# A change to a kernel

A Trainium2 kernel in raw Bass. Each change is traced through the code before it is run; then its result is given, and at the end why.

## The inputs

From the reference program:

~~~python
kernel_name = 'mk_decoder_preln_d1_seqx_r8_0a7ec4'
~~~

The reference program's inputs, by name, type and shape:

~~~text
x: float32 [8, 256, 256]
ctx_2048: float32 [8, 64, 256]
mask_1xSxS2_ff0: float32 [1, 256, 64]
L0_attn_W_in: float32 [8512, 256]
L0_attn_conv_w: float32 [4352, 1, 4]
L0_attn_conv_b: float32 [4352]
L0_attn_dt_bias: float32 [64]
L0_attn_A_log: float32 [64]
L0_attn_D_param: float32 [64]
L0_attn_norm_w: float32 [4096]
L0_attn_W_out: float32 [256, 4096]
L0_xattn_Wq: float32 [256, 2048]
L0_xattn_bq: float32 [2048]
L0_xattn_Wk: float32 [256, 512]
L0_xattn_bk: float32 [512]
L0_xattn_Wv: float32 [256, 512]
L0_xattn_bv: float32 [512]
L0_xattn_Wo: float32 [2048, 256]
L0_xattn_qn_w: float32 [128]
L0_xattn_kn_w: float32 [128]
L0_ffn_w_router: float32 [8, 256]
L0_ffn_wg: float32 [8, 640, 256]
L0_ffn_wu: float32 [8, 640, 256]
L0_ffn_wd: float32 [8, 256, 640]
L0_ffn_sg: float32 [2, 640, 256]
L0_ffn_su: float32 [2, 640, 256]
L0_ffn_sd: float32 [2, 256, 640]
~~~

## The kernel

This version passes the check below. Parts that the changes do not touch are left out, as marked.

~~~python
from contextlib import ExitStack
import concourse.bass as bass
from concourse import mybir
F32 = mybir.dt.float32
F32R = mybir.dt.float32r
I32 = mybir.dt.int32
U32 = mybir.dt.uint32
ALU = mybir.AluOpType
ACT = mybir.ActivationFunctionType
AX_X = mybir.AxisListType.X
P = 128
HID = 256
# ... lines 13 to 17 left out
TPG = TG // P
# ... lines 19 to 23 left out
        dve.bn_stats(st[:, n, :], x_of(t)).then_inc(ln_stats, 1)
    dve.wait_ge(ln_stats, stats_before + len(tiles))
    for n, t in enumerate(tiles):
        last = dve.bn_aggr(mv[:, n, :], st[:, n, :])
    last.then_inc(ln_aggr, 1)
LOG1P = (0.999999995286271, -0.4999990240751432, 0.3332996201155487, -0.24954129513611, 0.19675918024936162,
         -0.15305531407386763, 0.10603551345611961, -0.05695851244285219, 0.01985091841566344, -0.0032439045008046856)
def rank_steps(dve, then, score, earlier, above, tied, first, both):
    shape = [P, score.shape[1], score.shape[2], score.shape[2]]
    mine = score.unsqueeze(3).broadcast_to(shape)
    other = score.unsqueeze(2).broadcast_to(shape)
    then(dve.tensor_tensor(above, other, mine, ALU.is_gt))
    then(dve.tensor_tensor(tied, other, mine, ALU.is_equal))
    then(dve.tensor_tensor(tied, tied, earlier.unsqueeze(1).broadcast_to(shape), ALU.mult))
    then(dve.tensor_tensor(above, above, tied, ALU.add))
    then(dve.tensor_reduce(both, above, AX_X, ALU.add))
    then(dve.tensor_scalar(first[:, 0], both, 0.5, None, ALU.is_lt))
    then(dve.tensor_scalar(both, both, 1.5, None, ALU.is_lt))
    return dve.tensor_tensor(first[:, 1], both, first[:, 0], ALU.subtract)
def mamba_phase(nc, xres, ident, raw, banks, scratch, tiny, xT, next_loads, keys, split, x, w_xz, w_bc, w_dt, conv_w, conv_b, dt_bias, a_log, d_param, norm_w,
                w_out):
    xT_hi, xT_lo = xT
    ctx_T, wk, ctx_loaded, k_ready = keys
    wq_raw, wq_loaded, wq_copied, wq_split = split
    NCT = w_xz.shape[1]
    HD = 64
    HPT = P // HD
    NH = NCT * HPT
    CB = 2
    SEQ = 256
    BG = TG // SEQ
    TAPS = conv_w.shape[-1]
    CONV = TAPS - 1
    EPS = 1e-5
    N = NG * NCT
    XZ = 2 * KK * P
# ... lines 60 to 66 stand in the diff
        def sb(name, shape, dt=F32):
            return ctx.enter_context(nc.sbuf_tensor("m_" + name, shape, dt))
        def sem(name):
            s = ctx.enter_context(nc.semaphore("m_" + name))
            numbers.append(s.num)
            return s
        a_dram = nc.dram_tensor("a_by_head", [NG, NH, TG], F32, kind="Internal").ap()
        w_dram = nc.dram_tensor("w_split", [NCT, P, 4 * KK * P], F32, kind="Internal").ap()
        neg_half = tiny[:, 0:NT]
        d_ch = tiny[:, NT:NT + NCT]
        cb = tiny[:, NT + NCT:NT + NCT + conv_b.shape[1]]
        cw = sb("cw", [P, conv_w.shape[1], TAPS])
        won = sb("won", [P, NCT, HID])
        ones = sb("ones", [P, 1])
        cb_diag = sb("cb_diag", [P, 2 * BG, 2 * P])
        cb_off = sb("cb_off", [P, 2 * BG, P])
        dt = sb("dt", [P, 2 * TPG, NH])
        cum = sb("cum", [P, 2 * TPG, NH])
        wbc_hi = sb("wbc_hi", [P, KK, CB * P], F32R)
        wbc_lo = sb("wbc_lo", [P, KK, CB * P], F32R)
        wdt_hl = sb("wdt_hl", [P, KK, 2, NH], F32R)
        fold = sb("fold", [P, NH])
        dtb = sb("dtb", [P, NH])
        neg_a = sb("neg_a", [P, NH])
        nw = sb("nw", [P, NCT])
        upto = sb("upto", [P, P])
        neg_after = sb("neg_after", [P, P])
        mask = sb("mask", [P, 2 * P])
        st = sb("st", [P, NT, 6])
        mv = sb("mv", [P, NT, 2])
        rstd = sb("rstd", [P, NT])
        wxz = [sb(f"wxz{u}", [P, 2, 2, KK, P], F32R)[:] for u in range(3)]
        a_all = [sb(f"a_all{u}", [P, HPT, TG])[:] for u in range(3)]
        mat = sb("mat", [P, 3, 3 * HPT * BG * P])
        xc = sb("xc", [P, 2, TG])
        xs = sb("xs", [P, 2, TG])
        zs = sb("zs", [P, 2, TG])
        xdt = sb("xdt", [P, TPG, P])
        gy = sb("gy", [P, 2, TG])
        gT = sb("gT", [P, 2, TG])
        g_sq = sb("g_sq", [P, 2, TG])
        g_sum = sb("g_sum", [P, 2, TG])
        r_out = sb("r_out", [P, TPG])
        w_raw = raw[:, 0:RING * XZ].rearrange("p (r m) -> p r m", r=RING)
        late = raw[:, RING * XZ:]
        wbc = late[:, 0:KK * CB * P].rearrange("p (k c) -> p k c", k=KK)
        bxc = late[:, 0:CB * TG].rearrange("p (i t) -> p i t", i=CB)
        dtT = late[:, CB * TG:(CB + 1) * TG]
        aT = late[:, (CB + 1) * TG:(CB + 1) * TG + SEQ]
        t_u = late[:, (CB + 1) * TG + SEQ:(CB + 2) * TG].rearrange("p (t h) -> p t h", t=TPG)
        flat = scratch.rearrange("p t c -> p (t c)")
        bcT = flat[:, 0:CB * TG].rearrange("p (i t) -> p i t", i=CB)
        xn = flat[:, CB * TG:3 * CB * TG].rearrange("p (n c) -> p n c", n=EARLY)
        bps = flat[:, 2 * CB * TG:3 * CB * TG].rearrange("p (i t) -> p i t", i=CB)
        thz = flat[:, 6 * TG:7 * TG]
        t_z = flat[:, 7 * TG:7 * TG + SEQ].rearrange("p (t h) -> p t h", t=TPG)
        wdt = flat[:, 7 * TG + SEQ:7 * TG + SEQ + KK * NH].rearrange("p (k h) -> p k h", k=KK)
        def pb(name, banks=1):
            return ctx.enter_context(nc.psum_tensor("m_" + name, [P, banks * TG], F32))
        shared = [banks[:, b * TG:(b + 1) * TG] for b in range(4)]
        ps_x, ps_z, ps_t = shared[0:2], shared[2], shared[3]
        ps_y, ps_s = pb("ps_y"), pb("ps_s")
        ps_out = pb("ps_out", 2)
        x_loaded = [sem(f"x_loaded{g}") for g in range(NG)]
        wdt_loaded, wbc_loaded, small_loaded, late_loaded = (
            sem(n) for n in ("wdt_loaded", "wbc_loaded", "small_loaded", "late_loaded"))
        wo_loaded = [sem(f"wo_loaded{i}") for i in range(2)]
        raw_loaded = [sem(f"raw_loaded{u}") for u in range(RING)]
        w_stored = [sem(f"w_stored{u}") for u in range(3)]
        w_hi_act, w_hi_pool, w_lo_done, a_stored = (
# ... lines 137 to 144 stand in the diff
            sem(n) for n in ("dtT_ready", "dtT_done", "dt_ready", "dt_step", "dt_exp", "a_exp", "a_neg", "dA_done"))
        cum_ready, cum_done, aT_ready, aT_done = (
            sem(n) for n in ("cum_ready", "cum_done", "aT_ready", "aT_done"))
        halved, bc_ready, bc_scaled, bc_copied, bc_conv, bc_tanh, bc_done = (
            sem(n) for n in ("halved", "bc_ready", "bc_scaled", "bc_copied", "bc_conv", "bc_tanh", "bc_done"))
        cb_ready, cb_done = sem("cb_ready"), sem("cb_done")
        (x_ready, z_ready, t_ready, y_ready, out_ready, sum_ready) = (
            sem(n) for n in ("x_ready", "z_ready", "t_ready", "y_ready", "out_ready", "sum_ready"))
        (x_scaled, gap_done, exp_done, x_tanh, z_tanh, g_squared) = (
            sem(n) for n in ("x_scaled", "gap_done", "exp_done", "x_tanh", "z_tanh", "g_squared"))
        mat_off = sem("mat_off")
        (conv_step, x_silu, z_silu, xdt_done, mat_done, gy_done, g_done, sum_mean, x_added) = (
            sem(n) for n in ("conv_step", "x_silu", "z_silu", "xdt_done", "mat_done", "gy_done", "g_done",
                             "sum_mean", "x_added"))
        (g_summed, r_veps, r_done) = (sem(n) for n in ("g_summed", "r_veps", "r_done"))
        w_loaded, a_loaded = ([sem(f"{n}{u}") for u in range(3)] for n in ("w_loaded", "a_loaded"))
        def batches(ap):
            return ap.rearrange("p (b t) -> p b t", b=BG)
        def tile_bank(n):
            if n >= EARLY:
                return ps_s[:, n % 2 * HID:(n % 2 + 1) * HID]
            return (ps_out[:, 0:HID], ps_out[:, TG:TG + HID], ps_t[:, 0:HID], ps_x[1][:, 0:HID])[n % 4]
        def tile_whole(n):
            return n + 1 if n < EARLY else n // 2 * 2 + 2
        def bc_bank(h, i):
            if h > 0:
                return ps_s[:, :]
            return (ps_y[:, :], ps_z[:, :])[i]
        def bc_taps(h, i):
            if h > 0:
                return bps[:, i, :]
            return (ps_y[:, :], ps_z[:, :])[i]
        def kept(h):
            return slice(h % 2 * TPG, (h % 2 + 1) * TPG)
        def xn_slot(n):
            return n if n < EARLY else n % TPG
        def diagonal(u):
            return mat[:, u, 0:2 * HPT * BG * P].rearrange("p (h c) -> p h c", h=HPT)
        def beside(u):
            return mat[:, u, 2 * HPT * BG * P:].rearrange("p (h c) -> p h c", h=HPT)
        def first_rows(u, h, b):
            at = (h * BG + b) * 2 * P
            pair = mat[:, u, at:].rearrange("p (j t) -> p j t", t=P)
            step = (2 * HPT * BG * P + (h * BG + b) * P - at) // P
            return pair[:, 0:step + 1:step, :]
        def later_rows(u, h, b):
            at = (h * BG + b) * 2 * P + P
            return mat[:, u, at:at + P]
        block = ctx.enter_context(nc.Block())
        @block.sync
        def _(sp):
            x_t = x.rearrange("b (n p) c -> p (b n) c", p=P)
            def x_load(g):
                ts = slice(g * TPG, (g + 1) * TPG)
                sp.dma_start(xres[:, ts, :], x_t[:, ts, :]).then_inc(x_loaded[g], 16)
# ... lines 200 to 206 stand in the diff
                sp.dma_start(w_dram[c], wxz[c % 3].rearrange("p s w k m -> p (s w k m)").bitcast(F32))\
                    .then_inc(w_stored[c % 3], 16)
                if c + RING < NCT:
                    raw_load(c + RING)
            def w_load(n):
                sp.wait_ge(z_ready, n - 2)
                if n == NCT:
                    for u in range(3):
                        sp.wait_ge(w_stored[u], 16 * ((NCT - u + 2) // 3))
                sp.dma_start(wxz[n % 3].rearrange("p s w k m -> p (s w k m)").bitcast(F32), w_dram[n % NCT])\
                    .then_inc(w_loaded[n % 3], 16)
            def a_store(h):
                sp.wait_ge(aT_done, h + 1)
                for i in range(2):
                    sp.dma_start(a_dram[h].rearrange("h (r i t) -> i h r t", i=2, t=P)[i],
                                 aT[i * NH:(i + 1) * NH, :].rearrange("h (r t) -> h r t", t=P))\
                        .then_inc(a_stored, 16)
            def a_load(n):
                g, c, u = n // NCT, n % NCT, n % 3
                if n >= 3:
                    sp.wait_ge(gap_done, HPT * (n - 2))
                if c == 0:
                    sp.wait_ge(a_stored, 32 * (g + 1))
                row = a_dram[g, c * HPT:(c + 1) * HPT, :].rearrange("h t -> (h t)")
                sp.dma_start(a_all[u].rearrange("p h t -> p (h t)"), row.partition_broadcast(P))\
                    .then_inc(a_loaded[u], 16)
            x_load(0)
            x_load(1)
            sp.dma_start(wdt[:], w_dt).then_inc(wdt_loaded, 16)
            sp.dma_start(wbc[:], w_bc).then_inc(wbc_loaded, 16)
            for dst, src in ((cw[:], conv_w), (cb[:], conv_b), (dtb[:], dt_bias.partition_broadcast(P)),
                             (neg_a[:], a_log.partition_broadcast(P))):
                sp.dma_start(dst, src).then_inc(small_loaded, 16)
            for c in range(RING):
                raw_load(c)
            wo_load(0)
# ... lines 243 to 255 stand in the diff
                if k + 5 < N:
                    a_load(k + 5)
                if AHEAD <= k + 4 < NCT:
                    w_store(k + 4)
                elif NCT <= k + 4 < N:
                    w_load(k + 4)
                if j == 24 and 0 <= g < NG - 1:
                    a_store(g + 1)
                if k == (NG - 1) * NCT + 2:
                    sp.wait_ge(w_lo_done, NCT)
                    sp.wait_ge(a_stored, 32 * NG)
                    sp.wait_ge(cb_done, BG * NG)
                    for dst, src, loaded in next_loads:
                        sp.dma_start(dst, src).then_inc(loaded, 16)
        @block.gpsimd
        def _(pool):
            def consts():
                pool.memset(neg_half[:], -0.5).then_inc(consts_done, 1)
                pool.memset(ones[:], 1.0).then_inc(consts_done, 1)
                pool.memset(upto[:], 1.0).then_inc(consts_done, 1)
                pool.memset(neg_after[:], -1.0).then_inc(consts_done, 1)
                pool.memset(mask[:], 1.0).then_inc(consts_done, 1)
                pool.tensor_tensor(fold[:], ident[:, 0:NH], ident[:, NH:P], ALU.add).then_inc(fold_done, 1)
                pool.wait_ge(consts_done, 5)
                for tri in (upto[:], mask[:, 0:P], mask[:, P:2 * P]):
                    pool.affine_select(out=tri, in_=tri, compare_op=ALU.is_ge, fill=0.0, base=0,
                                       pattern=[[1, P]], channel_multiplier=-1).then_inc(consts_done, 1)
                pool.affine_select(out=neg_after[:], in_=neg_after[:], compare_op=ALU.is_gt, fill=0.0, base=0,
                                   pattern=[[-1, P]], channel_multiplier=1).then_inc(consts_done, 1)
            def ln_root(g):
                ts = slice(g * TPG, (g + 1) * TPG)
                pool.wait_ge(ln_aggr, g + 1)
                pool.tensor_scalar(rstd[:, ts], mv[:, ts, 1], EPS, 0.0, ALU.add, ALU.add).then_inc(ln_veps, 1)
                pool.wait_ge(ln_veps, g + 1)
                pool.tensor_tensor(rstd[:, ts], rstd[:, ts], neg_half[:, ts], ALU.pow).then_inc(ln_rstd, 1)
            def normalise(n):
                pool.wait_ge(ln_rstd, n // TPG + 1)
                pool.wait_ge(xT_ready, n - TPG - (TPG if n < EARLY + TPG else 0) + 1)
                pool.tensor_scalar(xn[:, xn_slot(n), :], xres[:, n, :], mv[:, n, 0:1], rstd[:, n:n + 1],
                                   ALU.subtract, ALU.mult).then_inc(normed_late, 1)
            def small_low():
                pool.wait_ge(small_hi, 2)
                pool.tensor_tensor(wdt_hl[:, :, 1, :], wdt[:], wdt_hl[:, :, 0, :].bitcast(F32), ALU.subtract)\
                    .then_inc(small_lo, 1)
                pool.tensor_tensor(wbc_lo[:], wbc[:], wbc_hi[:].bitcast(F32), ALU.subtract).then_inc(small_lo, 1)
            def part(c, s):
                return wxz[c % 3][:, s].rearrange("p w k m -> p (w k m)")
            def w_high(c):
                pool.wait_ge(raw_loaded[c % RING], 16 * (c // RING + 1))
                pool.wait_ge(z_ready, c - 2)
                pool.wait_ge(w_stored[c % 3], 16 * (c // 3))
                pool.tensor_copy(part(c, 0), w_raw[:, c % RING]).then_inc(w_hi_pool, 1)
            def w_low(c):
                if c < AHEAD:
                    pool.wait_ge(w_hi_act, c + 1)
                else:
# ... lines 312 to 322 stand in the diff
                pool.wait_ge(cb_done, (n // NCT + 1) * BG)
                pool.tensor_tensor(off, off, cb_off[:, g * BG:(g + 1) * BG, :].rearrange("p b t -> p (b t)").unsqueeze(1)
                                   .broadcast_to([P, HPT, BG * P]), ALU.mult).then_inc(mat_off, 1)
            def product(n):
                pool.wait_ge(gy_done, n + 1)
                pool.wait_ge(z_silu, n + 1)
                if n >= 2:
                    pool.wait_ge(out_ready, n - 1)
                    pool.wait_ge(g_squared, n - 1)
                pool.tensor_tensor(gT[:, n % 2, :], gy[:, n % 2, :], zs[:, n % 2, :], ALU.mult).then_inc(g_done, 1)
            def add_square(n):
                g, c = n // NCT, n % NCT
                pool.wait_ge(g_squared, n + 1)
                if c == 0:
                    if g >= 2:
                        pool.wait_ge(sum_ready, g - 1)
                    pool.tensor_copy(g_sum[:, g % 2, :], g_sq[:, n % 2, :]).then_inc(g_summed, 1)
                else:
                    pool.wait_ge(g_summed, n)
                    pool.tensor_tensor(g_sum[:, g % 2, :], g_sum[:, g % 2, :], g_sq[:, n % 2, :], ALU.add)\
                        .then_inc(g_summed, 1)
            def root(g):
                pool.wait_ge(sum_mean, g + 1)
                pool.tensor_scalar(r_out[:], r_out[:], 4 * EPS, 0.0, ALU.add, ALU.add).then_inc(r_veps, 1)
                pool.wait_ge(r_veps, g + 1)
                pool.tensor_tensor(r_out[:], r_out[:], neg_half[:, 0:TPG], ALU.pow).then_inc(r_done, 1)
            consts()
            ln_root(0)
            ln_root(1)
            small_low()
            for c in range(AHEAD):
                w_low(c)
            w_high(AHEAD)
            w_low(AHEAD)
            matrices_off(0)
            for n in range(N):
                g, j = n // NCT, n % NCT
                if j == 1 and n > 1:
                    root(g - 1)
                if n + 1 < N:
                    pool.wait_ge(mat_done, n + 2)
# ... lines 364 to 380 stand in the diff
                    if 7 <= j < 7 + TPG:
                        normalise((g + 2) * TPG + j - 7)
            root(NG - 1)
        @block.scalar
        def _(act):
            def xT_high(n):
                act.wait_ge(xT_ready, tile_whole(n))
                act.activation(xT_hi[:, :, n * P:(n + 1) * P], tile_bank(n).rearrange("p (k t) -> p k t", k=KK),
                               ACT.Copy).then_inc(xT_hi_done, 1)
            def dtT_copy(h):
                act.wait_ge(dtT_ready, h + 1)
                if h >= 1:
                    act.wait_ge(dt_ready, h)
                act.activation(dtT[:], ps_s[:, :], ACT.Copy).then_inc(dtT_done, 1)
            def soft_exp(h):
                act.wait_ge(dt_step, SOFT * h + 2)
                act.activation(t_u[:], t_u[:], ACT.Exp).then_inc(dt_exp, 1)
            def aT_copy(h):
                act.wait_ge(aT_ready, h + 1)
                if h >= 1:
                    act.wait_ge(a_stored, 32 * h)
                act.activation(aT[:], ps_s[:, 0:SEQ], ACT.Copy).then_inc(aT_done, 1)
            def bc_scale(h, i):
                m = h * CB + i
                act.wait_ge(bc_ready, m + 1)
                if h >= 1:
                    act.wait_ge(bc_done, m - CB + 1)
                act.activation(bxc[:, i, :], bc_bank(h, i), ACT.Identity, bias=cb[:, NCT + i:NCT + i + 1],
                               scale=cw[:, NCT + i, TAPS - 1:TAPS]).then_inc(bc_scaled, 1)
            def bc_copy(h, i):
                act.activation(bps[:, i, :], bc_bank(h, i), ACT.Copy).then_inc(bc_copied, 1)
            def bc_tanh_of(h, i):
                act.wait_ge(bc_conv, (h * CB + i + 1) * CONV)
                act.activation(bc_taps(h, i), bxc[:, i, :], ACT.Tanh).then_inc(bc_tanh, 1)
            def w_high(c):
                act.wait_ge(raw_loaded[c % RING], 16)
# ... lines 417 to 423 stand in the diff
                if n >= 2:
                    act.wait_ge(x_silu, n - 1)
                act.activation(xc[:, n % 2, :], ps_x[n % 2][:, :], ACT.Identity, bias=cb[:, c:c + 1],
                               scale=cw[:, c, TAPS - 1:TAPS]).then_inc(x_scaled, 1)
            def gaps(n, h):
                g, c, u = n // NCT, n % NCT, n % 3
                if h == 0:
                    act.wait_ge(a_loaded[u], 16 * (n // 3 + 1))
                    if c == 0:
                        act.wait_ge(cum_done, g + 1)
                    if n >= 3:
                        act.wait_ge(y_ready, n - 2)
                head = c * HPT + h
                for b in range(BG):
                    t = g % 2 * TPG + 2 * b
                    act.activation(first_rows(u, h, b),
                                   a_all[u][:, h, b * SEQ:(b + 1) * SEQ].rearrange("p (j t) -> p j t", t=P),
                                   ACT.Relu, bias=cum[:, t, head:head + 1], scale=-1.0)
                    last = act.activation(later_rows(u, h, b), a_all[u][:, h, b * SEQ + P:(b + 1) * SEQ],
                                          ACT.Relu, bias=cum[:, t + 1, head:head + 1], scale=-1.0)
                last.then_inc(gap_done, 1)
            def decays(n):
                act.wait_ge(gap_done, HPT * (n + 1))
                act.activation(mat[:, n % 3], mat[:, n % 3], ACT.Exp, scale=-1.0).then_inc(exp_done, 1)
            def square(n):
                act.wait_ge(g_done, n + 1)
                if n >= 2:
                    act.wait_ge(g_summed, n - 1)
                act.activation(g_sq[:, n % 2, :], gT[:, n % 2, :], ACT.Square).then_inc(g_squared, 1)
            def tanh_x(n):
                act.wait_ge(conv_step, (n + 1) * CONV)
                act.activation(ps_x[n % 2][:, :], xc[:, n % 2, :], ACT.Tanh).then_inc(x_tanh, 1)
            def tanh_z(n):
                act.wait_ge(z_ready, n + 1)
                if n >= 1:
                    act.wait_ge(z_silu, n)
                act.activation(thz, ps_z[:, :], ACT.Tanh, scale=0.5).then_inc(z_tanh, 1)
            def wq_high():
                act.wait_ge(wq_loaded, 16)
                act.wait_ge(z_ready, N)
                for k in range(KK):
                    act.activation(xT_hi[:, k, :], wq_raw[:, k, :], ACT.Copy).then_inc(wq_copied, 1)
            def prepare_next(n):
                h, j = n // NCT + 1, n % NCT
                if j == 3:
                    bc_scale(h, 0)
                if j == 4:
                    bc_copy(h, 0)
                if j == 6:
                    bc_scale(h, 1)
                if j == 7:
                    bc_copy(h, 1)
                if j == 8:
                    bc_tanh_of(h, 0)
                if j == 9:
                    dtT_copy(h)
                if j == 11:
                    bc_tanh_of(h, 1)
                if j == 13:
                    soft_exp(h)
                if j in (14, 28) and h + 1 < NG:
                    for n in range(2):
                        xT_high((h + 1) * TPG + n + (2 if j == 28 else 0))
                if j == 24:
                    aT_copy(h)
            act.wait_ge(wdt_loaded, 16)
# ... lines 490 to 499 stand in the diff
            act.wait_ge(small_lo, 2)
            bc_scale(0, 0)
            soft_exp(0)
            w_high(1)
            bc_scale(0, 1)
            for n in range(TPG, EARLY):
                xT_high(n)
            w_high(2)
# ... lines 508 to 523 stand in the diff
            tanh_x(0)
            decays(0)
            tanh_z(0)
            scale_x(1)
            gaps(1, 0)
            gaps(1, 1)
            tanh_x(1)
            decays(1)
            tanh_z(1)
# ... lines 533 to 538 stand in the diff
                if n + 2 < N:
                    gaps(n + 2, 0)
                if n + 2 < N:
                    gaps(n + 2, 1)
                if n + 1 < N:
                    tanh_x(n + 1)
                if n == N - 1:
                    wq_high()
                if n >= 1:
                    square(n - 1)
                if n + 1 < N:
                    tanh_z(n + 1)
                if n < N - NCT:
                    prepare_next(n)
                if n + 2 < N:
                    decays(n + 2)
            square(N - 1)
        @block.vector
        def _(dve):
            def tile_stats(n):
                if n % TPG == 0:
                    dve.wait_ge(x_loaded[n // TPG], 16)
                dve.bn_stats(st[:, n, :], xres[:, n, :]).then_inc(ln_stats, 1)
            def tile_aggr(g):
                dve.wait_ge(ln_stats, (g + 1) * TPG)
                for n in range(g * TPG, (g + 1) * TPG):
                    last = dve.bn_aggr(mv[:, n, :], st[:, n, :])
                last.then_inc(ln_aggr, 1)
            def normalise(n):
                dve.wait_ge(ln_rstd, n // TPG + 1)
                dve.tensor_scalar(xn[:, xn_slot(n), :], xres[:, n, :], mv[:, n, 0:1], rstd[:, n:n + 1],
                                  ALU.subtract, ALU.mult).then_inc(normed, 1)
            def xT_low(n):
                dve.wait_ge(xT_hi_done, tile_whole(n))
                ts = slice(n * P, (n + 1) * P)
                dve.tensor_tensor(xT_lo[:, :, ts], tile_bank(n).rearrange("p (k t) -> p k t", k=KK),
# ... lines 575 to 607 left out
            def bc_taps_of(h, i, k):
# ... lines 609 to 611 left out
                elif k == 1:
# ... lines 613 to 641 left out
            def matrices(n):
# ... lines 643 to 646 left out
                dve.tensor_tensor(diag, diag, cb_diag[:, g * BG:(g + 1) * BG, :].rearrange("p b t -> p (b t)").unsqueeze(1)
                                  .broadcast_to([P, HPT, BG * 2 * P]), ALU.mult).then_inc(mat_done, 1)
# ... lines 649 to 658 left out
            def x_times_dt(n):
                g, c = n // NCT, n % NCT
                dve.wait_ge(t_ready, n + 1)
                dve.tensor_tensor(xdt[:].rearrange("p t (h d) -> p t h d", h=HPT),
                                  ps_t[:, :].rearrange("p (t h d) -> p t h d", t=TPG, h=HPT),
                                  dt[:, kept(g), c * HPT:(c + 1) * HPT].unsqueeze(3)
                                  .broadcast_to([P, TPG, HPT, HD]), ALU.mult).then_inc(xdt_done, 1)
            def gate(n):
                c = n % NCT
                dve.wait_ge(y_ready, n + 1)
                if n == 0:
                    dve.wait_ge(late_loaded, 16 * (1 + HPT))
# ... lines 671 to 778 left out
            def wq_low(k, half):
                cols = slice(half * TOK // 2, (half + 1) * TOK // 2)
# ... lines 781 to 791 left out
        def _(pe):
# ... lines 793 to 804 left out
            def dt_proj(h):
                pe.wait_ge(xT_lo_done, (h + 1) * TPG)
                if h == 0:
                    pe.wait_ge(small_lo, 1)
                else:
                    pe.wait_ge(bc_copied, h * CB)
                ts = slice(h * TG, (h + 1) * TG)
# ... lines 812 to 841 left out
            def bc(h, i):
                if h == 0:
                    pe.wait_ge(small_lo, 2)
                elif i == 0:
# ... lines 846 to 852 left out
                ts, cols = slice(h * TG, (h + 1) * TG), slice(i * P, (i + 1) * P)
# ... lines 854 to 858 left out
            def c_times_b(h, b):
# ... lines 860 to 865 left out
                elif h == 0:
                    pe.wait_ge(aT_done, 1)
                elif h + 1 < NG:
# ... lines 869 to 877 left out
            def project(n, which, ps, ready):
                ts, u = slice(n // NCT * TG, (n // NCT + 1) * TG), n % 3
# ... lines 880 to 884 left out
            def x_proj(n):
# ... lines 886 to 888 left out
                    pe.wait_ge(w_loaded[n % 3], 16 * ((n - NCT) // 3 + 1))
                if n >= 2:
                    pe.wait_ge(x_silu, n - 1)
                elif n == 1:
                    pe.wait_ge(xT_lo_done, EARLY)
                project(n, 0, ps_x[n % 2], x_ready)
            def z_proj(n):
                if n >= 1:
                    pe.wait_ge(z_silu, n)
                else:
                    pe.wait_ge(bc_done, CB)
                project(n, 1, ps_z, z_ready)
            def transposes(n):
                pe.wait_ge(x_silu, n + 1)
                if n >= 1:
                    pe.wait_ge(xdt_done, n)
                else:
                    pe.wait_ge(xT_lo_done, EARLY)
                for q in range(TPG):
                    last = pe.transpose(ps_t[:, q * P:(q + 1) * P], xs[:, n % 2, q * P:(q + 1) * P], ident)
                last.then_inc(t_ready, 1)
            def scan(n):
                u = n % 3
                pe.wait_ge(xdt_done, n + 1)
                pe.wait_ge(mat_done, n + 1)
                pe.wait_ge(mat_off, n + 1)
                if n >= 1:
                    pe.wait_ge(gy_done, n)
                for b in range(BG):
                    for half, at in ((0, 0), (1, P)):
                        for h in range(HPT):
                            last = pe.matmul(ps_y[h * HD:(h + 1) * HD, b * SEQ + at:(b + 1) * SEQ],
                                             xdt[:, 2 * b + half, h * HD:(h + 1) * HD],
                                             later_rows(u, h, b) if half else first_rows(u, h, b),
                                             start=half == 0, stop=half == 1, skip_group_check=True)
                last.then_inc(y_ready, 1)
# ... lines 925 to 934 stand in the diff
                    last = pe.matmul(ps_out[:, q * HID:(q + 1) * HID], gT[:, n % 2, q * P:(q + 1) * P],
                                     won[:, c, :], start=c == 0 and q % 2 == 0, stop=c == NCT - 1,
                                     skip_group_check=True)
                last.then_inc(out_ready, 1)
            def sums(g):
                pe.wait_ge(g_summed, (g + 1) * NCT)
                if g < NG - 2:
                    pe.wait_ge(xT_lo_done, (g + 3) * TPG)
                elif g < NG - 1:
                    pe.wait_ge(cb_done, (g + 2) * BG)
                for q in range(TPG):
                    last = pe.matmul(ps_s[:, q:q + 1], g_sum[:, g % 2, q * P:(q + 1) * P], ones[:],
                                     start=True, stop=True)
                last.then_inc(sum_ready, 1)
            def context_keys(p):
                if p == 0:
                    pe.wait_ge(ctx_loaded, 16 * 4)
                if p < 2:
                    pe.wait_ge(x_silu, N - 1 + p)
                elif p == 2:
                    pe.wait_ge(z_silu, N)
                else:
                    pe.wait_ge(xdt_done, N)
                for k in range(KK):
                    last = pe.matmul(shared[p], ctx_T[:, k, p * P:(p + 1) * P], wk[:, k, :], start=k == 0,
                                     stop=k == KK - 1)
                last.then_inc(k_ready, 1)
            def prepare_next(n):
                h, j = n // NCT + 1, n % NCT
                if j == 2:
                    bc(h, 0)
                if j == 5:
                    bc(h, 1)
                if j == 8:
                    dt_proj(h)
# ... lines 970 to 1030 left out
def cross_attention_phase(nc, xres, ident, raw, banks, xn_ffn, logits, routes, wr_parts, wq_parts, x2_loaded, k_ready, wq_split, retired, next_weights,
# ... lines 1032 to 1048 left out
    with ExitStack() as ctx:
        def sb(name, shape, dt=F32):
            return ctx.enter_context(nc.sbuf_tensor("a_" + name, shape, dt))
        def sem(name):
            return ctx.enter_context(nc.semaphore("a_" + name))
# ... lines 1054 to 1107 left out
        bias_loaded, rows_loaded, wo_loaded = sem("bias_loaded"), sem("rows_loaded"), sem("wo_loaded")
# ... lines 1109 to 1140 left out
        def _(sp):
# ... lines 1142 to 1148 left out
            sp.dma_start(raw[:, 0:NH * HID], wo).then_inc(wo_loaded, 16)
# ... lines 1150 to 1164 left out
        def _(pool):
# ... lines 1166 to 1175 left out
            def ln_root(b):
                ts = slice(b * TB, (b + 1) * TB)
# ... lines 1178 to 1207 left out
        def _(act):
            def xT_high(b):
                act.wait_ge(xT_ready, b + 1)
                act.activation(xT_hi[:, b % 2].rearrange("p k (q t) -> p q k t", q=TB),
                               ps_m[:, :].rearrange("p (q k t) -> p q k t", q=TB, k=KK), ACT.Copy)\
                    .then_inc(xT_hi_done, 1)
# ... lines 1214 to 1226 left out
            def sT_copy(b, i):
# ... lines 1228 to 1230 left out
                act.activation(sT[:, i, :], unit_bank(b, i)[:, :], ACT.Copy).then_inc(sT_done, 1)
            def ss_copy(b):
# ... lines 1233 to 1235 left out
                act.activation(ss[:], ps_m[:, 0:TT], ACT.Copy).then_inc(ss_copied, 1)
            def vw_low(p, n):
# ... lines 1238 to 1241 left out
                for e in range(2):
                    last = act.activation(vw[0:SE, (2 * p + e) % RING, n, :], bank[0:SE, e * HID:(e + 1) * HID], ACT.Copy)
# ... lines 1244 to 1247 left out
            def pT_copy(b, q):
                act.wait_ge(pT_ready, b * TB + q + 1)
                act.activation(pT[:].rearrange("p n t -> p (n t)"), ps_t[:, :], ACT.Copy).then_inc(pT_done, 1)
# ... lines 1251 to 1258 left out
            xT_high(0)
# ... lines 1260 to 1265 left out
            for p in range(NP):
                act.wait_ge(kT_ready, p + 1)
                act.activation(kT[:, :, p * P:(p + 1) * P], ps_k[p].rearrange("p (v t) -> p v t", v=NKV), ACT.Copy)\
# ... lines 1269 to 1272 left out
            xT_high(1)
            for i in range(NU):
                sT_copy(0, i)
            def f_high(b):
# ... lines 1277 to 1279 left out
                elif b >= 1:
                    act.wait_ge(logits_ready, b)
                    act.wait_ge(x2_stored, 32 * b)
                act.activation(x2_parts(b)[0].rearrange("p k (q t) -> p q k t", q=TB),
                               ps_m[:, :].rearrange("p (q k t) -> p q k t", q=TB, k=KK), ACT.Copy)\
                    .then_inc(f_hi_done, 1)
            def logits_copy(b):
                act.wait_ge(logits_ready, b + 1)
                act.activation(logits[:, b * TB:(b + 1) * TB, :].rearrange("p q e -> p (q e)"), ps_m[:, 0:TB * E],
                               ACT.Copy).then_inc(logits_done, 1)
            for b in range(NB):
# ... lines 1291 to 1321 left out
                if b + 2 < NB:
                    xT_high(b + 2)
            act.wait_ge(soft_step, SCORE_IN)
            act.activation(logits[:, 0:ranked, :], logits[:, 0:ranked, :], ACT.Exp, scale=-1.0).then_inc(exp_done, 1)
# ... lines 1326 to 1495 left out
        def _(pe):
# ... lines 1497 to 1505 left out
            def q_pair(b, n):
# ... lines 1507 to 1510 left out
                elif b >= 1:
# ... lines 1512 to 1539 left out
            def scores_T(b, i):
# ... lines 1541 to 1547 left out
                elif i == 0:
                    pe.wait_ge(q_done, b * HP + HP - 3)
                elif i < NU - 1:
# ... lines 1551 to 1569 left out
            def value_weights(p, n):
                if n < 2:
                    if p == 0:
                        pe.wait_ge(wo_loaded, 16)
# ... lines 1574 to 1617 left out
            def f_logits(b):
# ... lines 1619 to 1621 left out
                for q in range(TB):
                    ts = slice(q * P, (q + 1) * P)
# ... lines 1624 to 1697 left out
def ffn_phase(nc, xres, ident, raw, xn, xT_parts, score, routes, wr_parts, inputs_loaded, w_gate_up, w_down, out):
# ... lines 1699 to 1701 left out
    I = w_gate_up.shape[-1]
# ... lines 1703 to 1717 left out
    with ExitStack() as ctx:
        def sb(name, shape, dt=F32):
            return ctx.enter_context(nc.sbuf_tensor("f_" + name, shape, dt))
        def sem(name):
            return ctx.enter_context(nc.semaphore("f_" + name))
# ... lines 1723 to 1755 left out
        before = xg[:, 3, 0:2 * NT * E].rearrange("p (r t e) -> p r t e", r=2, t=NT)
# ... lines 1757 to 1817 left out
        def _(pool):
# ... lines 1819 to 1839 left out
            def w_low(j):
                pool.wait_ge(w_hi_done, 2 * j - 1)
                s = j % SLOTS
                pool.tensor_tensor(wgu_lo[:, s], wgu_raw[:], wgu_hi[:, s].bitcast(F32), ALU.subtract)\
                    .then_inc(w_split, 1)
                pool.tensor_tensor(wd_lo[:, s], wd_raw[:], wd_hi[:, s].bitcast(F32), ALU.subtract)\
                    .then_inc(w_split, 1)
# ... lines 1847 to 1867 left out
            for j in range(2, E_ALL):
# ... lines 1869 to 1879 left out
                w_low(j)
# ... lines 1881 to 1892 left out
        def _(act):
            def next_high(n):
                if n == 0:
                    act.wait_ge(raw_loaded, 32)
                act.activation(piece(wgu_hi[:, 1], wd_hi[:, 1], n), piece(wgu_raw, wd_raw, n), ACT.Copy)\
                    .then_inc(next_hi_done, 1)
            def part_high(it):
                cols = slice(it * P, (it + 1) * P)
                act.activation(wgu_hi[:, 0, :, :, cols], wgu_raw[:, :, :, cols], ACT.Copy).then_inc(part_hi_done, 1)
            def xT_high(i):
                n = DONE + i
                act.wait_ge(xT_ready, i + 1)
                act.activation(xT_hi[:, :, n * P:(n + 1) * P],
                               ps_xT[i % 2][:, 0:KK * P].rearrange("p (k t) -> p k t", k=KK),
                               ACT.Copy).then_inc(xT_hi_done, 1)
# ... lines 1908 to 1910 left out
            def dense(d):
                def to_hi(k):
# ... lines 1913 to 1919 left out
                    act.activation(h_hi[u % 2][:, it, :], h[:, n % 2, 0:TG], ACT.Copy).then_inc(h_hi_done, 1)
                for k in range(HT):
# ... lines 1922 to 1925 left out
                    elif d == 1:
# ... lines 1927 to 1930 left out
                    if d == 0 and k == 0:
                        xT_high(0)
                        xT_high(1)
                        for it in range(2, IT):
                            part_high(it)
                    if d == 0 and k == 3:
                        act.activation(wd_hi[:, 0], wd_raw, ACT.Copy).then_inc(w_hi_done, 1)
                    if d == 0 and k == 1:
                        act.wait_ge(route_step, 1)
                        act.activation(score[:, DONE:, :], score[:, DONE:, :], ACT.Exp, scale=-1.0).then_inc(score_exp, 1)
# ... lines 1941 to 1943 left out
            def gT_high(t):
# ... lines 1945 to 1947 left out
                act.activation(gT_hi[:, t % 2], ps_gT[:, 0:KK * P].rearrange("p (k t) -> p k t", k=KK), ACT.Copy)\
# ... lines 1949 to 1956 left out
            def hT_high(t):
# ... lines 1958 to 1962 left out
                act.activation(th_hi[t % 2], ps_hT[:, 0:I].rearrange("p (i t) -> p i t", i=IT), ACT.Copy)\
                    .then_inc(hT_hi_done, 1)
            def y_out(t):
# ... lines 1966 to 1968 left out
                act.activation(y[:, t % XR, :], ps_y[:, 0:HID], ACT.Copy).then_inc(y_done, 1)
# ... lines 1970 to 1985 left out
        def _(dve):
            def part_low(it):
                cols = slice(it * P, (it + 1) * P)
# ... lines 1989 to 1995 left out
            def xT_low(i):
                n = DONE + i
                dve.wait_ge(xT_hi_done, i + 1)
                ts = slice(n * P, (n + 1) * P)
# ... lines 2000 to 2081 left out
            def dense(d):
# ... lines 2083 to 2096 left out
                for u in range(UNITS):
                    for k in range(u * IT, (u + 1) * IT):
# ... lines 2099 to 2103 left out
                        elif d == 1:
# ... lines 2105 to 2170 left out
        def _(pe):
# ... lines 2172 to 2178 left out
            def late_logits():
                pe.wait_ge(xT_lo_done, LATE)
                for n in range(DONE, NT):
                    ts = slice(n * P, (n + 1) * P)
# ... lines 2183 to 2187 left out
            def dense(d):
                s = (E_ALL - 1) * d % SLOTS
                def gate_up(u):
                    ts = slice(u * TG, (u + 1) * TG)
# ... lines 2192 to 2195 left out
                    for it in range(IT):
# ... lines 2197 to 2200 left out
                        for g, (bank, free, ready) in enumerate(((ps_gate, silu_done, gate_ready),
# ... lines 2202 to 2204 left out
                            elif d == 1:
                                pe.wait_ge(chunk_done, NCH * TILES)
                            cols = slice(it * P, (it + 1) * P)
# ... lines 2208 to 2219 left out
                def down(u):
# ... lines 2221 to 2225 left out
                    for q in range(TPG):
                        if u > 0:
                            pe.wait_ge(out_added, (unit - 1) * TPG + q // 2 * 2 + 2)
                        elif d == 1:
# ... lines 2230 to 2418 left out
~~~

## The check

Each version is built for the chip and then run in the instruction-level simulator with its race detector on. The run must end, and the outputs must be finite and agree with the reference within bounds. A version can fail by a data race, a semaphore race, a deadlock, NaN or inf, wrong values, a read of memory that it has not written, or a refusal by the build. The simulator fills memory that was never written with NaN and refuses most reads of bytes that still belong to an earlier tile.

## Change 1, to the kernel above

~~~diff
--- before.py
+++ after.py
@@ -60,7 +60,6 @@
     RING = 4
     AHEAD = 3
     EARLY = 2 * TPG
-    WO_ACT = NCT // 2
     SOFT = 3 + len(LOG1P)
     numbers = []
     with ExitStack() as ctx:
@@ -137,8 +136,8 @@
             sem(n) for n in ("w_hi_act", "w_hi_pool", "w_lo_done", "a_stored"))
         consts_done, fold_done, ln_stats, ln_aggr, ln_veps, ln_rstd = (
             sem(n) for n in ("consts_done", "fold_done", "ln_stats", "ln_aggr", "ln_veps", "ln_rstd"))
-        small_hi, small_lo, won_act, won_pool = (
-            sem(n) for n in ("small_hi", "small_lo", "won_act", "won_pool"))
+        small_hi, small_lo, won_done = (
+            sem(n) for n in ("small_hi", "small_lo", "won_done"))
         normed, normed_late, xT_ready, xT_hi_done, xT_lo_done = (
             sem(n) for n in ("normed", "normed_late", "xT_ready", "xT_hi_done", "xT_lo_done"))
         dtT_ready, dtT_done, dt_ready, dt_step, dt_exp, a_exp, a_neg, dA_done = (
@@ -200,7 +199,7 @@
             def raw_load(c):
                 sp.dma_start(w_raw[:, c % RING], w_xz[:, c, :]).then_inc(raw_loaded[c % RING], 16)
             def wo_load(i):
-                cs = (slice(0, WO_ACT), slice(WO_ACT, NCT))[i]
+                cs = slice(i * NCT // 2, (i + 1) * NCT // 2)
                 sp.dma_start(won[:, cs, :], w_out[:, cs, :]).then_inc(wo_loaded[i], 16)
             def w_store(c):
                 sp.wait_ge(w_lo_done, c + 1)
@@ -243,13 +242,14 @@
             sp.dma_start(nw[:], norm_w).then_inc(late_loaded, 16)
             for i in range(HPT):
                 sp.dma_start(d_ch[i * HD:(i + 1) * HD, :], d_param[i].partition_broadcast(HD)).then_inc(late_loaded, 16)
-            for c in range(AHEAD):
+            w_store(0)
+            wo_load(1)
+            for c in range(1, AHEAD):
                 w_store(c)
             x_load(2)
             a_store(0)
             for n in range(3):
                 a_load(n)
-            wo_load(1)
             x_load(3)
             for k in range(-2, N):
                 g, j = k // NCT, k % NCT
@@ -312,11 +312,6 @@
                     pool.wait_ge(w_hi_pool, c - AHEAD + 1)
                 pool.tensor_tensor(part(c, 1), w_raw[:, c % RING], part(c, 0).bitcast(F32), ALU.subtract)\
                     .then_inc(w_lo_done, 1)
-            def weigh_out(c):
-                if c == WO_ACT:
-                    pool.wait_ge(wo_loaded[1], 16)
-                    pool.wait_ge(late_loaded, 16 * (1 + HPT))
-                pool.tensor_scalar(won[:, c, :], won[:, c, :], nw[:, c:c + 1], None, ALU.mult).then_inc(won_pool, 1)
             def matrices_off(n):
                 g, off = n // NCT % 2, beside(n % 3)
                 pool.wait_ge(exp_done, n + 1)
@@ -364,17 +359,16 @@
                     matrices_off(n + 1)
                 if n + 4 < NCT:
                     w_high(n + 4)
-                    w_low(n + 4)
                 if n < N - 1:
                     product(n)
+                if n + 4 < NCT:
+                    w_low(n + 4)
                 if n % NCT > 0:
                     add_square(n - 1)
                 if n == N - 1:
                     product(n)
                 if n % NCT == NCT - 1:
                     add_square(n)
-                if n < NCT - WO_ACT:
-                    weigh_out(WO_ACT + n)
                 if g < NG - 2:
                     if j == 5:
                         ln_root(g + 2)
@@ -417,7 +411,7 @@
                 act.activation(wxz[c][:, 0].rearrange("p w k m -> p (w k m)"), w_raw[:, c % RING], ACT.Copy)\
                     .then_inc(w_hi_act, 1)
             def weigh_out(c):
-                act.activation(won[:, c, :], won[:, c, :], ACT.Copy, scale=nw[:, c:c + 1]).then_inc(won_act, 1)
+                act.activation(won[:, c, :], won[:, c, :], ACT.Copy, scale=nw[:, c:c + 1]).then_inc(won_done, 1)
             def scale_x(n):
                 c = n % NCT
                 act.wait_ge(x_ready, n + 1)
@@ -490,10 +484,10 @@
             act.activation(wdt_hl[:, :, 0, :], wdt[:], ACT.Copy).then_inc(small_hi, 1)
             act.wait_ge(wbc_loaded, 16)
             act.activation(wbc_hi[:], wbc[:], ACT.Copy).then_inc(small_hi, 1)
+            for n in range(TPG):
+                xT_high(n)
             act.wait_ge(small_loaded, 16 * 4)
             act.activation(neg_a[:], neg_a[:], ACT.Exp).then_inc(a_exp, 1)
-            for n in range(TPG):
-                xT_high(n)
             w_high(0)
             dtT_copy(0)
             act.wait_ge(halved, 2)
@@ -508,16 +502,17 @@
             scale_x(0)
             act.wait_ge(wo_loaded[0], 16)
             act.wait_ge(late_loaded, 16 * (1 + HPT))
-            for c in range(0, 3):
+            for c in range(0, 11):
                 weigh_out(c)
             aT_copy(0)
-            for c in range(3, 6):
+            for c in range(11, 14):
                 weigh_out(c)
             bc_tanh_of(0, 0)
-            for c in range(6, 9):
+            for c in range(14, 17):
                 weigh_out(c)
             bc_tanh_of(0, 1)
-            for c in range(9, WO_ACT):
+            act.wait_ge(wo_loaded[1], 16)
+            for c in range(17, 26):
                 weigh_out(c)
             gaps(0, 0)
             gaps(0, 1)
@@ -533,6 +528,8 @@
             gaps(2, 0)
             gaps(2, 1)
             decays(2)
+            for c in range(26, NCT):
+                weigh_out(c)
             for n in range(1, N):
                 if n + 1 < N:
                     scale_x(n + 1)
@@ -925,10 +922,8 @@
             def out_proj(n):
                 g, c = n // NCT, n % NCT
                 pe.wait_ge(g_done, n + 1)
-                if n < WO_ACT:
-                    pe.wait_ge(won_act, n + 1)
-                elif n < NCT:
-                    pe.wait_ge(won_pool, n - WO_ACT + 1)
+                if n < NCT:
+                    pe.wait_ge(won_done, n + 1)
                 if c == 0 and g > 0:
                     pe.wait_ge(x_added, g * TPG)
                 for q in range(TPG):
~~~

### Trace

1. The diff, hunk by hunk.
 - `WO_ACT` is deleted.
 - `won_act` and `won_pool` become one semaphore, `won_done`.
 - `wo_load(i)` slices `won` by `i * NCT // 2` instead of `WO_ACT`.
 - On the sync queue, `wo_load(1)` moves from after the first `a_load`s to right after `w_store(0)`.
 - The pool `weigh_out` is deleted, with its waits on `wo_loaded[1]` and `late_loaded`, and its call in the pool loop.
 - In the pool loop, `w_low(n + 4)` moves behind `product(n)`.
 - The scalar `weigh_out` increments `won_done`.
 - In the scalar prologue, `xT_high(0..TPG-1)` moves ahead of the `small_loaded` wait and the `neg_a` Exp.
 - The scalar `weigh_out` ranges become 0-11, 11-14, 14-17, then a wait on `wo_loaded[1]`, 17-26, and later 26-NCT.
 - `out_proj(n)` waits `won_done` at n + 1 for n < NCT.

2. The value of NCT. `pool.tensor_tensor(fold[:], ident[:, 0:NH], ident[:, NH:P], ALU.add)` has output `fold` of shape [P, NH], so P - NH = NH and NH = 64. `HPT = P // HD` = 128 // 64 = 2 and `NH = NCT * HPT`, so NCT = 32. The old `WO_ACT` was 16.

3. The load slices. Python evaluates `i * NCT // 2` as (i * 32) // 2. For i = 0 the slice is 0:16, and for i = 1 it is 16:32. They match the old slices and cover `won` exactly. `wo_loaded[0]` covers chunks 0 to 15 and `wo_loaded[1]` covers 16 to 31.

4. The scalar `weigh_out` calls against these slices. `act.wait_ge(wo_loaded[0], 16)` and `act.wait_ge(late_loaded, 16 * (1 + HPT))` come first, the latter at 48. That matches one `nw` load plus two `d_ch` loads.
 - Range 0-11 touches chunks 0..10, inside the first load.
 - Range 11-14, after `aT_copy(0)`, touches 11, 12 and 13, inside the first load.
 - Range 14-17, after `bc_tanh_of(0, 0)`, touches 14, 15 and 16.
 - `bc_tanh_of(0, 1)` follows, and only then `act.wait_ge(wo_loaded[1], 16)`.
 Chunk 16 is the first chunk of the second load, and `weigh_out(16)` is issued before the wait on that load.

5. Question: does some other wait order `weigh_out(16)` behind the DMA of `won[:, 16:32, :]`? Only `wo_loaded[1]` is incremented by that DMA. Its old waiter was the pool's `weigh_out` at `c == WO_ACT`, which is deleted, and the only printed waiter now is the scalar one after chunk 16. Earlier scalar waits are `wo_loaded[0]`, `late_loaded`, `aT_ready` and `bc_conv`, the last counting vector steps. None is raised by this DMA or by an instruction shown waiting on it.
 Nor is any printed scalar wait before chunk 16 on a later DMA of the same sync queue. The Trainium skill, in its DMA page, says that completion is not FIFO per issuing engine and that only the full count means that a DMA's data has landed. `aT_copy(0)` and `bc_tanh_of(0, 0)` sit before chunk 16 but depend on PE and vector work, which gives time and no order.

6. What the unordered pair does. The DMA writes `won[:, 16, :]`. The activation reads and rewrites the same 256 columns in place. If the DMA lands late, the activation reads unwritten bytes and the DMA then restores unscaled weights. If it lands early, the values are right but the pair is still unordered. The load is issued once `w_lo_done` reaches 1, quite early, so in simulated time the data may well be there. The race detector works on order, so either timing leaves a read against a DMA write, and a write against a DMA write, with nothing between.

7. The moved `w_store(0)` and `wo_load(1)`. `w_store(0)` waits for `w_lo_done` at 1, raised by the pool's `w_low(0)`, which needs `w_hi_act` at 1 from scalar `w_high(0)`. That scalar call precedes every `weigh_out`, so the scalar wait on `wo_loaded[1]` closes no cycle with it. Stores 1 and 2 keep their order after it.

8. Pool order. `w_low(n + 4)` now sits behind `product(n)`, which waits `gy_done` at n + 1, `z_silu` at n + 1, and for n >= 2 `out_ready` at n - 1. At n = 0, `w_low(4)` follows `product(0)`, which needs scan 0. Would scan 0 need chunk 4? It reads `xdt`, whose source is chunk 0, and `mat` slot 0, so no data dependence exists. `product(0)` also precedes `out_proj(0)`, which needs only `won_done` at 1. The order of `project` calls on the tensor queue is left out, so how far ahead it runs cannot be read. At the last trip, n = 27, the call is `w_low(31)`, still before chunk 31 is used. `w_high(n + 4)` and `w_low(n + 4)` keep their relative order, and `product` writes `gT`, disjoint from `wxz`.

9. `xT_high` moved up. It waits on `xT_ready` and writes `xT_hi` from the tile banks. `neg_a` is untouched by it and still waits `small_loaded` at 64. `dtT_copy(0)` still follows both. No new dependence of the transposes on `a_exp` is printed.

10. `won_done` counts. The scalar queue issues chunks 0..31 in order and is strict FIFO. `out_proj(n)` waits n + 1, which is the n + 1st increment from one engine, so the count names the right chunk. Chunks 26-31 are weighed before the scalar loop starts at n = 1, ahead of `out_proj(26)`. A `[P, 1]` scale with `Copy` was already used on this engine, and the operands are SBUF fp32.

11. Weighing. The fault in steps 4 and 5 holds on every schedule: `weigh_out(16)` is unordered with the second `w_out` load. Wrong or NaN values need late DMA timing and so rank below it. The other moves close as far as the printed lines reach. The forecast is a data race on `won[:, 16, :]`.

Verdict before the run: it fails with a data race (chance of passing: 4 in 100).

### Result

The version failed with a data race.

~~~text
RaceCondition: Single-core race (core 0)
READ(m_won) without proper synchronization with prior op WRITE(m_won) that updates m_wo_loaded1 to 16, but this READ only waited on m_wo_loaded1 >= 0. The prior op is SDMA packets on HWDGE queue of SP (qSPDynamicHW) engines 0,1,2,3,4,5,6,7,8,9,10,11,12,13,14,15 (#18 on engine 0).
Prior Instruction I-92 :  SP DMACopy out=[dt.float32@m_won_set+4096:[[8192, 128], [1, 4096]]] in=[dt.float32@in_w_out_set+4096:[[8192, 128], [1, 4096]]] queue=qSPDynamicHW mode=Copy oob_is_err=True cce_op=AluOpType.bypass single_packet=False ant_dge_precooked=True  update:S[m_wo_loaded1]+=16
Current Instruction I-2501 : ACT Activation out=[dt.float32@m_won_set+4096:[[8192, 128], [1, 256]]] in=[dt.float32@m_won_set+4096:[[8192, 128], [1, 256]], 0, dt.float32@m_nw_set+16:[[32, 128], [1, 1]], 0] func=ActivationFunctionType.Copy  update:S[m_won_done]++1
~~~

## Why change 1 failed

Another version passed the same check. Against the failing version:

~~~diff
--- before.py
+++ after.py
@@ -508,11 +508,11 @@
             for c in range(11, 14):
                 weigh_out(c)
             bc_tanh_of(0, 0)
-            for c in range(14, 17):
+            for c in range(14, 16):
                 weigh_out(c)
             bc_tanh_of(0, 1)
             act.wait_ge(wo_loaded[1], 16)
-            for c in range(17, 26):
+            for c in range(16, 26):
                 weigh_out(c)
             gaps(0, 0)
             gaps(0, 1)
~~~

`won` has NCT = 32 chunks of HID = 256 columns. `wo_load(1)` writes chunks 16 to 31 and raises `wo_loaded[1]` to 16. The scalar queue runs `for c in range(14, 17): weigh_out(c)`, then `bc_tanh_of(0, 1)`, and only then `act.wait_ge(wo_loaded[1], 16)`. `weigh_out(16)` therefore reads the second load before its wait. The message gives the arithmetic: I-2501 reads from element 4096 = 16 × 256, the first column of the DMA I-92, having waited on `m_wo_loaded1 >= 0`. In the passing kernel the scalar engine stopped at `range(9, WO_ACT)`, chunk 15, and the pool took chunk 16 behind `pool.wait_ge(wo_loaded[1], 16)`.

The repair ends the early loop at 16 and starts the loop after the wait at 16. This cures the fault: the read of chunk 16 now follows the full count of `wo_loaded[1]`. The `won_done` order is unchanged.

The rule comes from the code and the message, and the Trainium skill's DMA page supports it: only the full increment of 16 means that the data has landed. A chip can be harmed too. A late DMA would let the activation read old bytes, then overwrite its result with unscaled weights. No run on a chip is shown, and an early DMA would hide the bad values.

The trace in hindsight. Step 4 decided it, and step 5 closed off other orderings; the message confirms chunk 16 (4096 / 256) and NCT = 32 (8192 / 256). Step 5 is false where "Earlier scalar waits are" lists four semaphores: `wdt_loaded`, `raw_loaded`, `small_lo`, `halved` and others are waited on earlier too, though no printed one is raised by this DMA. Step 8 is false in "needs only `won_done` at 1": `out_proj(0)` also has `pe.wait_ge(g_done, n + 1)`, which is 1. Its list of the waits of `product(n)` is also incomplete: for n >= 2 the code has `pool.wait_ge(g_squared, n - 1)` beside the wait on `out_ready`. Step 8 left the order of the `project` calls open, since those lines are left out. The repaired version keeps the moved `w_low`, `wo_load(1)` and `xT_high` and passes, which settles those doubts for the check only.

To carry over. When a load is split over two semaphores and the consuming loops are re-cut, compare each loop's last index before a wait with the first index of the slice that this wait guards. When a consumer block is removed from another engine, check that the waits it held reappear ahead of the first moved access.
